# Software pipelining of the affine layernorm block and double buffering of the state recurrence block

A Trainium2 kernel in raw Bass, reviewed for correctness before it was run.

## The reference

~~~python
import numpy as np
import jax
import jax.numpy as jnp
def _softmax(x, axis=-1):
    return jax.nn.softmax(x, axis=axis)
def _gelu(x):
    return jax.nn.gelu(x, approximate=True)
def _silu(x):
    return jax.nn.silu(x)
def _sigmoid(x):
    return jax.nn.sigmoid(x)
def _layernorm(x, axis=-1, eps=1e-05):
    m = jnp.mean(x, axis=axis, keepdims=True)
    v = jnp.var(x, axis=axis, keepdims=True)
    return (x - m) / jnp.sqrt(v + eps)
def _scatter_add(tgt, idx, src, axis=0):
    return tgt.at[idx].add(src)
def _segment_sum(src, seg, n):
    return jax.ops.segment_sum(src, seg, n)
kernel_name = 'mk_early_fusion_d2_tok_img256_r4_f450c7'
def setup_inputs(seed: int=0):
    np.random.seed(seed)
    _w = jnp.asarray
    def _rec_inputs():
        import jax
        import jax.numpy as jnp
        _rk = jax.random.key(seed)
        x = -7.10856e-05 + 0.999911 * jax.random.normal(jax.random.fold_in(_rk, 1), (8, 64, 128, 64), jnp.float32)
        txt = -0.000161634 + 0.479995 * jax.random.normal(jax.random.fold_in(_rk, 2), (8, 32, 64), jnp.float32)
        return (x, txt)
    x, txt = _rec_inputs()
    def _L0_tok_setup():
        import jax, jax.numpy as jnp
        import numpy as np
        PATCH_LEN = 16
        STRIDE = 8
        PAD = 8
        key = jax.random.key(seed)
        k1, k2 = jax.random.split(key)
        x = jax.random.normal(k1, (32, 64, 128, 64), dtype=jnp.float32)
        in_feat = 64 * (PATCH_LEN // 2 + 1) * 2
        W = jax.random.normal(k2, (64, in_feat), dtype=jnp.float32) * 0.02
        return {'x': x, 'W': W}
    _L0_tok_all = _L0_tok_setup()
    _L0_tok_in = {k: v for k, v in _L0_tok_all.items() if k in ('W',)}
    del _L0_tok_all
    def _L0_attn_setup():
        import jax, jax.numpy as jnp
        import numpy as np
        HEADS = 8
        key = jax.random.key(seed)
        k1, k2, k3 = jax.random.split(key, 3)
        b, n, d = (4, 512, 64)
        x = jax.random.normal(k1, (b, n, d), dtype=jnp.float32)
        w_qkv = jax.random.normal(k2, (d, 3 * d), dtype=jnp.float32) * d ** (-0.5)
        b_qkv = jnp.zeros((3 * d,), dtype=jnp.float32)
        w_out = jax.random.normal(k3, (d, d), dtype=jnp.float32) * d ** (-0.5)
        b_out = jnp.zeros((d,), dtype=jnp.float32)
        return {'x': x, 'w_qkv': w_qkv, 'b_qkv': b_qkv, 'w_out': w_out, 'b_out': b_out}
    _L0_attn_all = _L0_attn_setup()
    _L0_attn_in = {k: v for k, v in _L0_attn_all.items() if k in ('w_qkv', 'b_qkv', 'w_out', 'b_out')}
    del _L0_attn_all
    def _L0_ffn_setup():
        import jax, jax.numpy as jnp
        import numpy as np
        B, S, H, F, E, K = (8, 1024, 64, 128, 16, 2)
        EPS = 1e-05
        key = jax.random.key(seed)
        ks = jax.random.split(key, 9)
        sc = 0.02
        return {'x': jax.random.normal(ks[0], (B, S, H), dtype=jnp.float32), 'gate_w': jax.random.normal(ks[1], (H, E), dtype=jnp.float32) * sc, 'gate_b': jnp.zeros((E,), dtype=jnp.float32), 'w1': jax.random.normal(ks[2], (E, H, F), dtype=jnp.float32) * sc, 'b1': jnp.zeros((E, F), dtype=jnp.float32), 'w2': jax.random.normal(ks[3], (E, F, H), dtype=jnp.float32) * sc, 'b2': jnp.zeros((E, H), dtype=jnp.float32), 'gamma': jnp.ones((H,), dtype=jnp.float32), 'beta': jnp.zeros((H,), dtype=jnp.float32)}
    _L0_ffn_all = _L0_ffn_setup()
    _L0_ffn_in = {k: v for k, v in _L0_ffn_all.items() if k in ('gate_w', 'gate_b', 'w1', 'b1', 'w2', 'b2', 'gamma', 'beta')}
    del _L0_ffn_all
    def _L1_attn_setup():
        import jax, jax.numpy as jnp
        import numpy as np
        U_DECAY = 0.97
        X_DECAY = 0.97
        LN_EPS = 1e-05
        L1_EPS = 1e-12
        def _ln(x):
            m = jnp.mean(x, axis=-1, keepdims=True)
            v = jnp.mean((x - m) ** 2, axis=-1, keepdims=True)
            return (x - m) * jax.lax.rsqrt(v + LN_EPS)
        key = jax.random.key(seed)
        k0, k1, k2, k3 = jax.random.split(key, 4)
        B, T, d, n = (8, 64, 64, 256)
        embeddings = jax.random.normal(k0, (B, T, d), dtype=jnp.float32)
        E = jax.random.normal(k1, (d, n), dtype=jnp.float32) / n ** 0.5
        Dx = jax.random.normal(k2, (n, d), dtype=jnp.float32) / d ** 0.5
        Dy = jax.random.normal(k3, (n, d), dtype=jnp.float32) / d ** 0.5
        return {'embeddings': embeddings, 'E': E, 'Dx': Dx, 'Dy': Dy}
    _L1_attn_all = _L1_attn_setup()
    _L1_attn_in = {k: v for k, v in _L1_attn_all.items() if k in ('E', 'Dx', 'Dy')}
    del _L1_attn_all
    def _L1_ffn_setup():
        import jax, jax.numpy as jnp
        import numpy as np
        B, S, D, H, E, K = (8, 2048, 64, 256, 8, 2)
        key = jax.random.key(seed)
        ks = jax.random.split(key, 7)
        s_in = 1.0 / np.sqrt(D)
        s_hid = 1.0 / np.sqrt(H)
        return {'x': jax.random.normal(ks[0], (B, S, D), dtype=jnp.float32), 'Wg': jax.random.uniform(ks[1], (E, D), jnp.float32, -s_in, s_in), 'bg': jax.random.uniform(ks[2], (E,), jnp.float32, -s_in, s_in), 'W1': jax.random.uniform(ks[3], (E, H, D), jnp.float32, -s_in, s_in), 'b1': jax.random.uniform(ks[4], (E, H), jnp.float32, -s_in, s_in), 'W2': jax.random.uniform(ks[5], (E, D, H), jnp.float32, -s_hid, s_hid), 'b2': jax.random.uniform(ks[6], (E, D), jnp.float32, -s_hid, s_hid)}
    _L1_ffn_all = _L1_ffn_setup()
    _L1_ffn_in = {k: v for k, v in _L1_ffn_all.items() if k in ('Wg', 'bg', 'W1', 'b1', 'W2', 'b2')}
    del _L1_ffn_all
    return {'x': x, 'txt': txt, 'L0_tok_W': _L0_tok_in['W'], 'L0_attn_w_qkv': _L0_attn_in['w_qkv'], 'L0_attn_b_qkv': _L0_attn_in['b_qkv'], 'L0_attn_w_out': _L0_attn_in['w_out'], 'L0_attn_b_out': _L0_attn_in['b_out'], 'L0_ffn_gate_w': _L0_ffn_in['gate_w'], 'L0_ffn_gate_b': _L0_ffn_in['gate_b'], 'L0_ffn_w1': _L0_ffn_in['w1'], 'L0_ffn_b1': _L0_ffn_in['b1'], 'L0_ffn_w2': _L0_ffn_in['w2'], 'L0_ffn_b2': _L0_ffn_in['b2'], 'L0_ffn_gamma': _L0_ffn_in['gamma'], 'L0_ffn_beta': _L0_ffn_in['beta'], 'L1_attn_E': _L1_attn_in['E'], 'L1_attn_Dx': _L1_attn_in['Dx'], 'L1_attn_Dy': _L1_attn_in['Dy'], 'L1_ffn_Wg': _L1_ffn_in['Wg'], 'L1_ffn_bg': _L1_ffn_in['bg'], 'L1_ffn_W1': _L1_ffn_in['W1'], 'L1_ffn_b1': _L1_ffn_in['b1'], 'L1_ffn_W2': _L1_ffn_in['W2'], 'L1_ffn_b2': _L1_ffn_in['b2']}
def reference(x, txt, L0_tok_W, L0_attn_w_qkv, L0_attn_b_qkv, L0_attn_w_out, L0_attn_b_out, L0_ffn_gate_w, L0_ffn_gate_b, L0_ffn_w1, L0_ffn_b1, L0_ffn_w2, L0_ffn_b2, L0_ffn_gamma, L0_ffn_beta, L1_attn_E, L1_attn_Dx, L1_attn_Dy, L1_ffn_Wg, L1_ffn_bg, L1_ffn_W1, L1_ffn_b1, L1_ffn_W2, L1_ffn_b2):
    import jax
    import jax.numpy as jnp
    def _L0_tok_ref(x, W):
        import jax, jax.numpy as jnp
        import numpy as np
        PATCH_LEN = 16
        STRIDE = 8
        PAD = 8
        B, C, T, V = x.shape
        xp = jnp.pad(x, ((0, 0), (0, 0), (0, PAD), (0, 0)), mode='edge')
        Tp = T + PAD
        N = (Tp - PATCH_LEN) // STRIDE + 1
        idx = jnp.arange(N)[:, None] * STRIDE + jnp.arange(PATCH_LEN)[None, :]
        patches = xp[:, :, idx, :]
        patches = jnp.transpose(patches, (0, 4, 2, 3, 1))
        xf = jnp.fft.rfft(patches, axis=-2, norm='ortho')
        F = xf.shape[-2]
        x_real = xf.real.reshape(B, V, N, F * C)
        x_imag = xf.imag.reshape(B, V, N, F * C)
        x_emb = jnp.concatenate([x_real, x_imag], axis=-1)
        x_emb = x_emb @ W.T
        return x_emb.reshape(B, V * N, -1)
    def _L0_attn_ref(x, w_qkv, b_qkv, w_out, b_out):
        import jax, jax.numpy as jnp
        import numpy as np
        HEADS = 8
        b, n, d = x.shape
        h = HEADS
        dh = d // h
        scale = d ** (-0.5)
        qkv = x @ w_qkv + b_qkv
        q, k, v = jnp.split(qkv, 3, axis=-1)
        to_heads = lambda t: t.reshape(b, n, h, dh).transpose(0, 2, 1, 3)
        q, k, v = (to_heads(q), to_heads(k), to_heads(v))
        dots = jnp.einsum('bhid,bhjd->bhij', q, k) * scale
        attn = jax.nn.softmax(dots, axis=-1)
        out = jnp.einsum('bhij,bhjd->bhid', attn, v)
        out = out.transpose(0, 2, 1, 3).reshape(b, n, d)
        return out @ w_out + b_out
    def _L0_ffn_ref(x, gate_w, gate_b, w1, b1, w2, b2, gamma, beta):
        import jax, jax.numpy as jnp
        import numpy as np
        B, S, H, F, E, K = (8, 1024, 64, 128, 16, 2)
        EPS = 1e-05
        gate_logits = x @ gate_w + gate_b
        topk_vals, topk_idx = jax.lax.top_k(gate_logits, K)
        topk_w = jax.nn.softmax(topk_vals, axis=-1)
        h = jax.nn.relu(jnp.einsum('bsh,ehf->bsef', x, w1) + b1)
        expert_out = jnp.einsum('bsef,efh->bseh', h, w2) + b2
        sel = jnp.take_along_axis(expert_out, topk_idx[:, :, :, None], axis=2)
        moe = jnp.sum(topk_w[..., None] * sel, axis=2)
        y = x + moe
        mu = jnp.mean(y, axis=-1, keepdims=True)
        var = jnp.var(y, axis=-1, keepdims=True)
        return (y - mu) / jnp.sqrt(var + EPS) * gamma + beta
    def _L1_attn_ref(embeddings, E, Dx, Dy):
        import jax, jax.numpy as jnp
        import numpy as np
        U_DECAY = 0.97
        X_DECAY = 0.97
        LN_EPS = 1e-05
        L1_EPS = 1e-12
        def _ln(x):
            m = jnp.mean(x, axis=-1, keepdims=True)
            v = jnp.mean((x - m) ** 2, axis=-1, keepdims=True)
            return (x - m) * jax.lax.rsqrt(v + LN_EPS)
        B, T, d = embeddings.shape
        n = E.shape[1]
        def step(carry, v_prev):
            x_state, rho = carry
            x_update = jax.nn.relu(v_prev @ Dx.T)
            x_t = X_DECAY * x_state + x_update
            x_t = x_t / jnp.maximum(jnp.sum(jnp.abs(x_t), axis=-1, keepdims=True), L1_EPS)
            a_star = jnp.einsum('bdn,bn->bd', rho, x_t)
            y_core = _ln(a_star) @ Dy.T
            y_t = jax.nn.relu(y_core) * jax.nn.relu(x_t)
            v_star = _ln(y_t @ E.T)
            rho_t = U_DECAY * rho + _ln(v_prev)[:, :, None] * x_t[:, None, :]
            return ((x_t, rho_t), v_star)
        x0 = jnp.zeros((B, n), dtype=embeddings.dtype)
        rho0 = jnp.zeros((B, d, n), dtype=embeddings.dtype)
        _, vs = jax.lax.scan(step, (x0, rho0), jnp.swapaxes(embeddings, 0, 1))
        return jnp.swapaxes(vs, 0, 1)
    def _L1_ffn_ref(x, Wg, bg, W1, b1, W2, b2):
        import jax, jax.numpy as jnp
        import numpy as np
        B, S, D, H, E, K = (8, 2048, 64, 256, 8, 2)
        gate_scores = jnp.einsum('bsd,ed->bse', x, Wg) + bg
        topk_scores, topk_idx = jax.lax.top_k(gate_scores, K)
        topk_probs = jax.nn.softmax(topk_scores, axis=-1)
        combine = jnp.sum(topk_probs[..., None] * jax.nn.one_hot(topk_idx, E, dtype=x.dtype), axis=-2)
        out = jnp.zeros_like(x)
        for e in range(E):
            h = jax.nn.relu(jnp.einsum('bsd,hd->bsh', x, W1[e]) + b1[e])
            y = jnp.einsum('bsh,dh->bsd', h, W2[e]) + b2[e]
            out = out + combine[..., e:e + 1] * y
        return out
    h = _L0_tok_ref(x, L0_tok_W)
    h = jnp.concatenate([h, txt], axis=1)
    h = h + _L0_attn_ref(_layernorm(h, axis=-1), L0_attn_w_qkv, L0_attn_b_qkv, L0_attn_w_out, L0_attn_b_out)
    h = h + _L0_ffn_ref(_layernorm(h, axis=-1), L0_ffn_gate_w, L0_ffn_gate_b, L0_ffn_w1, L0_ffn_b1, L0_ffn_w2, L0_ffn_b2, L0_ffn_gamma, L0_ffn_beta)
    h = h + _L1_attn_ref(_layernorm(h, axis=-1), L1_attn_E, L1_attn_Dx, L1_attn_Dy)
    h = h + _L1_ffn_ref(_layernorm(h, axis=-1), L1_ffn_Wg, L1_ffn_bg, L1_ffn_W1, L1_ffn_b1, L1_ffn_W2, L1_ffn_b2)
    return h
_drawn_inputs = setup_inputs
def setup_inputs(seed=0):
    import zlib
    import numpy as np
    out = dict(_drawn_inputs(seed))
    spreads = {'L0_attn_b_qkv': (0.0, 0.1),
     'L0_attn_b_out': (0.0, 0.1),
     'L0_ffn_gate_b': (0.0, 0.1),
     'L0_ffn_b1': (0.0, 0.703),
     'L0_ffn_b2': (0.0, 0.1),
     'L0_ffn_gamma': (1.0, 0.2),
     'L0_ffn_beta': (0.0, 0.1)}
    factors = {'L0_ffn_w1': 4.185, 'L0_ffn_w2': 2.896, 'L1_ffn_b1': 4.857, 'L1_ffn_b2': 3.869}
    for name, (base, spread) in spreads.items():
        noise = np.random.default_rng([zlib.crc32(name.encode()), seed]).standard_normal(out[name].shape)
        drawn = base * np.exp(spread * noise) if base else spread * noise
        out[name] = jnp.asarray(drawn.astype(out[name].dtype))
    for name, factor in factors.items():
        out[name] = (out[name] * factor).astype(out[name].dtype)
    return out
~~~

## The kernel before

This version passed the check below.

Parts that the change does not touch are left out, as marked.

~~~python
from contextlib import ExitStack
import numpy as np
import concourse.bass as bass
from concourse import mybir
from concourse.alu_op_type import AluOpType as ALU
F32 = mybir.dt.float32
BF16 = mybir.dt.bfloat16
U32 = mybir.dt.uint32
ACT = mybir.ActivationFunctionType
AX = mybir.AxisListType
P = 128
B, C, T, V, D = 8, 64, 128, 64, 64
STRIDE, PATCH = 8, 16
WIN = T // STRIDE
TXT = 32
TOK = V * WIN
SEQ = TOK + TXT
NT = -(-SEQ // P)
FULL = SEQ // P
CH = SEQ // 3
NC = SEQ // CH
HEADS, DH = 8, 8
QUAD = 4
HG = HEADS // QUAD
PARTS = 3
KS = PARTS * PARTS * DH
KPAD = 96
KMAX = KPAD + PARTS
LN_EPS = 1e-5
DECAY = 0.97
NN = 256
L1_EPS = 1e-12
EINS = 16
PAIRS = [(0, 0), (0, 1), (1, 0), (0, 2), (2, 0), (1, 1)]
GK = len(PAIRS) * EINS
# ... lines 36 to 62 left out
class Program:
    def __init__(self, nc, ctx, arg, const, out):
        self.nc, self.ctx, self.arg, self.const, self.out = nc, ctx, arg, const, out
        self.hid = ctx.enter_context(nc.sbuf_tensor("hid", [P, B, NT, D], F32))
        self.eye = ctx.enter_context(nc.sbuf_tensor("eye", [P, P], F32))
        self.eye_bf = ctx.enter_context(nc.sbuf_tensor("eye_bf", [P, P], BF16))
        self.eps = ctx.enter_context(nc.sbuf_tensor("eps", [P, NT], F32))
        self.minus_half = ctx.enter_context(nc.sbuf_tensor("minus_half", [P, NT], F32))
        self.qk_scr = nc.dram_tensor("qk_scr", (B, 2, HEADS, PARTS, DH, SEQ), BF16, kind="Internal").ap()
        self.v_scr = nc.dram_tensor("v_scr", (B, P, NT * HEADS * 32), F32, kind="Internal").ap()
        self.sum_scr = nc.dram_tensor("sum_scr", (B, P, HG * SEQ), F32, kind="Internal").ap()
        self.max_scr = nc.dram_tensor("max_scr", (B, PARTS, HEADS * FULL + HG, P), BF16, kind="Internal").ap()
        self.sems, self.sem_ctx = [], ExitStack()
    def sem(self, name):
        self.sems.append(self.sem_ctx.enter_context(self.nc.semaphore(name)))
        return self.sems[-1]
    def software_dma_sem(self, name):
        return self.ctx.enter_context(self.nc.semaphore(name))
# ... lines 81 to 88 left out
def tokens_stage(g):
# ... lines 90 to 97 left out
    NR = 2 * (PATCH // 2 + 1)
    with ExitStack() as c:
        sb = lambda n, s, d=F32: c.enter_context(nc.sbuf_tensor(n, s, d))
# ... lines 101 to 105 left out
        p_fold = c.enter_context(nc.psum_tensor("p_fold", [P, 512], F32))
        p_tok = c.enter_context(nc.psum_tensor("p_tok", [P, 512], F32))
        p_turn = c.enter_context(nc.psum_tensor("p_turn", [P, 4, 2, D], F32))
# ... lines 109 to 178 left out
def wait_alone(engine, sem, value, alone):
    engine.wait_ge(sem, value)
    engine.sem_inc(alone, 1)
def layernorm_stats(nc, dve, n, src, st, mv, sems):
    stats_done, moments_done, rstd_done, alone = sems
    for t in range(NT):
        nc.vector.bn_stats(st[:, t, :], src(t)).then_inc(stats_done, 1)
    wait_alone(dve, stats_done, NT * (n + 1), alone)
    for t in range(NT):
        nc.vector.bn_aggr(mv[:, t, 0:2], st[:, t, :]).then_inc(moments_done, 1)
def layernorm_apply(nc, dve, n, src, dst, mv, sems, rows_done, twice=False):
    dve.wait_ge(sems[2], 2 * n + 2)
    for t in range(NT):
        rows = src(t) if not twice else src(t).unsqueeze(1).to_broadcast([P, 2, D])
        nc.vector.tensor_scalar(dst(t), rows, mv[:, t, 0:1], mv[:, t, 2:3], ALU.subtract, ALU.mult)\
            .then_inc(rows_done, 1)
def layernorm_dve(nc, dve, n, src, dst, st, mv, sems, rows_done):
    layernorm_stats(nc, dve, n, src, st, mv, sems)
    layernorm_apply(nc, dve, n, src, dst, mv, sems, rows_done)
def layernorm_pool(g, pool, n, mv, sems):
    nc = g.nc
    stats_done, moments_done, rstd_done, alone = sems
    pool.wait_ge(moments_done, NT * (n + 1))
    nc.gpsimd.tensor_tensor(mv[:, :, 3], mv[:, :, 1], g.eps[:, :], ALU.add).then_inc(rstd_done, 1)
    pool.wait_ge(rstd_done, 2 * n + 1)
    nc.gpsimd.tensor_tensor(mv[:, :, 2], mv[:, :, 3], g.minus_half[:, :], ALU.pow).then_inc(rstd_done, 1)
def project_stage(g):
# ... lines 206 to 213 left out
    with ExitStack() as c:
        sb = lambda n, s, d=F32: c.enter_context(nc.sbuf_tensor(n, s, d))
        ps = lambda n, s: c.enter_context(nc.psum_tensor(n, s, F32))
# ... lines 217 to 258 left out
        def _(dve):
            dve.wait_ge(set_up, 5 + HEADS)
            def stats(b):
                layernorm_stats(nc, dve, b, lambda t: hid[:, b, t, :], st, mv, ln)
            def norm(b):
                dve.wait_ge(turned, b)
                layernorm_apply(nc, dve, b, lambda t: hid[:, b, t, :], lambda t: xn[:, t, :], mv, ln, normed)
# ... lines 266 to 301 left out
        def _(pe):
            pe.wait_ge(w_in, 32)
            with pe.Fori(0, B) as b:
                pe.wait_ge(xT_ready, b)
                for t in range(NT):
                    wait_alone(pe, normed, NT * b + t + 1, pe_alone)
                    last = nc.tensor.transpose(p_turn[0:D, t // 3, (t % 3) * P:(t % 3) * P + P], xn[:, t, :], g.eye[:])
                last.then_inc(turned, 1)
# ... lines 310 to 323 left out
def attend_stage(g):
    nc = g.nc
    NSUM = HG * NC
    UNITS = FULL * 2 + 1
    NU = NSUM * UNITS
# ... lines 329 to 331 left out
    NCH = len(chunks)
    MROWS = HEADS * FULL + HG
    GROUPS = [[n * UNITS + 2 * j, n * UNITS + 2 * j + 1] if j < FULL else [n * UNITS + 2 * j]
              for n in range(NSUM) for j in range(FULL + 1)]
    ERING = 6
# ... lines 337 to 345 left out
    with ExitStack() as c:
        sb = lambda n, s, d=F32: c.enter_context(nc.sbuf_tensor(n, s, d))
        ps = lambda n, s: c.enter_context(nc.psum_tensor(n, s, F32))
# ... lines 349 to 363 left out
        def pad_rows(do, engine, s):
            flat = lambda st, lo, hi: st[s][lo:hi, :, :].rearrange("p h t -> p (h t)").bitcast(U32)
            for n, (rows, value) in enumerate(((flat(q_st, 64, KPAD), 0), (flat(k_st, 64, KPAD), 0), (flat(k_st, KPAD, P), 0x3F803F80))):
                if n:
                    engine.wait_ge(set_up[s], n)
                do.memset(rows, value).then_inc(set_up[s], 1)
        def load_half(sp, b, s, quad):
            heads = slice(quad * QUAD, quad * QUAD + QUAD)
# ... lines 372 to 380 left out
        HALF_IN = 16 * (PARTS + PARTS * PARTS)
# ... lines 382 to 429 left out
        MAX_IN = 16 * (PARTS + HG)
# ... lines 431 to 564 left out
def join_stage(g):
# ... lines 566 to 571 left out
    W = HEADS * 32
    with ExitStack() as c:
        sb = lambda n, s, d=F32: c.enter_context(nc.sbuf_tensor(n, s, d))
        ps = lambda n, s: c.enter_context(nc.psum_tensor(n, s, F32))
# ... lines 576 to 605 left out
        def _(pe):
            pe.wait_ge(w_in, 32)
            with pe.Fori(0, B // 2) as i:
                for s in range(2):
                    b = 2 * i + s
                    pe.wait_ge(sums_in[s], 16 * i + 16)
                    pe.wait_ge(scaled, 2 * b)
                    for t in range(NT):
                        for quad in range(HG):
# ... lines 615 to 621 left out
                    for a in range(3):
                        wait_alone(pe, scaled, 2 * b + (1 if a < 2 else 2), pe_alone)
                        wait_alone(pe, back_copied, 3 * b + a, pe_alone)
                        for t in range(3 * a, 3 * a + 3):
                            last = nc.tensor.transpose(p_back[0:D, 0, (t % 3) * P:(t % 3) * P + P],
# ... lines 627 to 643 left out
        def _(dve):
            dve.wait_ge(set_up, 4)
            with dve.Fori(0, B) as b:
# ... lines 647 to 651 left out
                nc.vector.tensor_tensor(att[:, 0:FULL, :, :].rearrange("p t h d -> p (t h) d"),
                                        p_full[:, :, :, 0:DH].rearrange("p t h d -> p (t h) d"),
                                        inv[:, 0:FULL, :].rearrange("p t h -> p (t h)").unsqueeze(2)
                                        .to_broadcast([P, FULL * HEADS, DH]), ALU.mult).then_inc(scaled, 1)
                nc.vector.tensor_tensor(att[0:TXT, FULL, :, :], p_last_h[:, :, 0:DH],
                                        inv[0:TXT, FULL, :].unsqueeze(2).to_broadcast([TXT, HEADS, DH]), ALU.mult).then_inc(scaled, 1)
                dve.wait_ge(projected, b + 1)
                nc.vector.tensor_tensor(hid[:, b, 0:FULL, :].rearrange("p t d -> p (t d)"),
                                        hid[:, b, 0:FULL, :].rearrange("p t d -> p (t d)"), p_out[:, 0, :], ALU.add).then_inc(added, 1)
                nc.vector.tensor_tensor(hid[0:TXT, b, FULL, :], hid[0:TXT, b, FULL, :], p_out[0:TXT, 1, 0:D], ALU.add).then_inc(added, 1)
def split_parts(nc, eng, value, part, rest, done, count):
    nc.vector.tensor_copy(part[0], value).then_inc(done, 1)
# ... lines 664 to 669 left out
def gate_block(g, pre, E, gate_w, gate_b, keep, x12_all, x13_all, cT_all):
# ... lines 671 to 679 left out
    with ExitStack() as c:
        sb = lambda n, s, d=F32: c.enter_context(nc.sbuf_tensor(pre + n, s, d))
        ps = lambda n, s: c.enter_context(nc.psum_tensor(pre + n, s, F32))
# ... lines 683 to 722 left out
        def _(pe):
            pe.wait_ge(w_in, 48)
            with pe.Fori(0, B) as b:
                pe.wait_ge(xT_ready, b)
                wait_alone(pe, normed, NT * b + NT, pe_alone)
                for t in range(NT):
                    last = nc.tensor.transpose(p_turn[:, t // 3, (t % 3) * P:(t % 3) * P + P],
# ... lines 730 to 736 left out
                pe.wait_ge(stacked, len(PAIRS) * (b + 1))
                wait_alone(pe, c_kept, 2 * b, pe_alone)
                for t in range(NT):
                    last = nc.tensor.transpose(p_ct[t // FULL][:, (t % FULL) * P:(t % FULL) * P + P],
# ... lines 741 to 769 left out
        def _(dve):
            dve.wait_ge(w_in, 48)
            def stats(b):
                layernorm_stats(nc, dve, b, lambda t: hid[:, b, t, :], st, mv, ln)
            def norm(b):
                dve.wait_ge(turned, b)
                if keep is not None:
                    dve.wait_ge(kept, b)
                layernorm_apply(nc, dve, b, lambda t: hid[:, b, t, :], lambda t: xn[:, t, :, :], mv, ln, normed, twice=True)
            def choose(b):
                wide = lambda v: v.unsqueeze(2).to_broadcast([P, NT, E])
                dve.wait_ge(logits_done, b + 1)
                nc.vector.tensor_tensor(logit[:, :, :], p_log[:, :, :], gb[:, :].unsqueeze(1).to_broadcast([P, NT, E]),
                                        ALU.add).then_inc(step, 1)
                wait_alone(dve, step, 10 * b + 1, ln[3])
                for t in range(NT):
# ... lines 786 to 792 left out
                dve.wait_ge(gap_exp, b + 1)
                nc.vector.tensor_scalar(den[:, :], gap_e[:, :], 1.0, None, ALU.add).then_inc(step, 1)
                dve.wait_ge(step, 10 * b + 3)
                nc.vector.reciprocal(w1[:, :], den[:, :]).then_inc(step, 1)
# ... lines 797 to 800 left out
                dve.wait_ge(step, 10 * b + 6)
                nc.vector.tensor_tensor(w2[:, :], gap_e[:, :], w1[:, :], ALU.mult).then_inc(step, 1)
                nc.vector.tensor_tensor(is1[:, :, :], is1[:, :, :], wide(w1[:, :]), ALU.mult).then_inc(step, 1)
                dve.wait_ge(step, 10 * b + 8)
                nc.vector.tensor_tensor(is2[:, :, :], is2[:, :, :], wide(w2[:, :]), ALU.mult).then_inc(step, 1)
                dve.wait_ge(step, 10 * b + 9)
                nc.vector.tensor_tensor(cw[:, :, :], is1[:, :, :], is2[:, :, :], ALU.add).then_inc(step, 1)
                dve.wait_ge(step, 10 * b + 10)
                dve.wait_ge(stacked, len(PAIRS) * b)
# ... lines 810 to 817 left out
def experts_block(g, pre, E, H, w1_arg, b1_arg, w2_arg, b2_arg, turned_weights, x12_all, x13_all, cT_all, acc, send):
    nc = g.nc
    HALVES = H // P
    HID = E * HALVES
    ALL = NC * HID
    ZR, RR, HR = 3, 4, 6
    AHEAD = 4
# ... lines 825 to 830 left out
    with ExitStack() as c:
        sb = lambda n, s, d=F32: c.enter_context(nc.sbuf_tensor(pre + n, s, d))
        ps = lambda n, s: c.enter_context(nc.psum_tensor(pre + n, s, F32))
# ... lines 834 to 852 left out
        N_IN = 3 + len(PAIRS) + (2 * E + 1 if turned_weights else 3)
        with ExitStack() as c2:
            sb2 = lambda n, s, d=F32: c2.enter_context(nc.sbuf_tensor(pre + n, s, d))
# ... lines 856 to 858 left out
            if turned_weights:
                w1_raw = sb2("w1_raw", [P, E, HALVES, 2, D])
                w2_raw = sb2("w2_raw", [P, E // 2, H])
                WQ = HID + HID // 2
            block = c2.enter_context(nc.Block())
            @block.sync
            def _(sp):
                sp.dma_start(pick[:], g.const["pick"]).then_inc(w_in, 16)
                sp.dma_start(part_of[:], g.const["part_of"]).then_inc(w_in, 16)
                sp.dma_start(b1_row[:], b1_arg.rearrange("e (f h) -> (e f) h", h=P)).then_inc(w_in, 16)
# ... lines 869 to 901 left out
            def _(dve):
# ... lines 903 to 919 left out
                dve.wait_ge(split, 10)
                nc.vector.tensor_scalar(b2_sel[:, :], b2_part[0][:, :], part_of[:, 0:1], None, ALU.mult).then_inc(split, 1)
                for i in range(1, PARTS):
                    dve.wait_ge(split, 10 + i)
                    nc.vector.scalar_tensor_tensor(b2_sel[:, :], b2_part[i][:, :], part_of[:, i:i + 1], b2_sel[:, :],
                                                   ALU.mult, ALU.add).then_inc(split, 1)
                dve.wait_ge(split, 10 + PARTS)
                nc.vector.tensor_copy(b2s[:, :], b2_sel[:, :])
# ... lines 928 to 937 left out
        def _(pe):
            def cols(rows, b, a):
                return rows[:, b, a * CH:a * CH + CH]
            def first(b, m):
# ... lines 942 to 948 left out
            def spread_gates(b, m):
                if tile_of(m)[2]:
                    return
                for j in (m, m + 1):
                    a, e, _ = tile_of(j)
                    pe.wait_ge(weighted, ALL * b + max(j - 1, 0))
                    nc.tensor.matmul(p_c[:, e % 2, 0:CH], pick_bf[:, e, :], cols(cT_all, b, a), start=True, stop=True)\
                        .then_inc(spread, 1)
            def second(b, m):
                a, k = divmod(m, HID)
                if k == 0:
                    wait_alone(pe, sum_copied, NC * b + max(a - 1, 0), pe_alone)
                    nc.tensor.matmul(p_y[0:D, a % 2, 0:CH], b2s[:, :], cols(cT_all, b, a), start=True, stop=False,
                                     skip_group_check=True)
# ... lines 963 to 968 left out
            with pe.Fori(0, B) as b:
# ... lines 970 to 976 left out
                for r in range(3):
                    pe.wait_ge(sum_copied, NC * b + NC)
                    wait_alone(pe, added, 6 * b + 2 * r, pe_alone)
                    for t in range(3 * r, 3 * r + 3):
                        last = nc.tensor.transpose(p_t[:, t % 3, :, :].rearrange("p q d -> p (q d)"), yT[:, t * P:t * P + P], g.eye[:])
# ... lines 982 to 999 left out
        def _(dve):
            with dve.Fori(0, B) as b:
                for m in range(ALL):
                    a, e, f = tile_of(m)
                    dve.wait_ge(relu_done, ALL * b + m + 1)
                    dve.wait_ge(spread, NC * E * b + a * E + e + 1)
                    dve.wait_ge(summed, ALL * b + max(m - HR + 1, 0))
                    nc.vector.tensor_tensor(hidden[:, m % HR, :], raw[:, m % RR, :], p_c[:, e % 2, 0:CH], ALU.mult)\
                        .then_inc(weighted, 1)
                for r in range(3):
                    rows = acc[:, b, 3 * r:3 * r + 3, :]
                    dve.wait_ge(y_turned, 3 * b + r + 1)
                    for q in range(2):
                        if q:
                            dve.wait_ge(added, 6 * b + 2 * r + 1)
                        nc.vector.tensor_tensor(rows, rows, p_t[:, :, q, :], ALU.add).then_inc(added, 1)
def affine_block(g, pre, xn_all, gamma_arg, beta_arg):
    nc, hid = g.nc, g.hid
    ln = [g.sem(pre + n) for n in ("stats", "moments", "rstd", "alone")]
    w_in, normed, step = g.sem(pre + "w_in"), g.sem(pre + "normed"), g.sem(pre + "step")
    with ExitStack() as c:
        sb = lambda n, s, d=F32: c.enter_context(nc.sbuf_tensor(pre + n, s, d))
        st, mv, y = sb("st", [P, NT, 6]), sb("mv", [P, NT, 4]), sb("y", [P, NT, D])
        gamma, beta = sb("gamma", [P, D]), sb("beta", [P, D])
        block = c.enter_context(nc.Block())
        @block.sync
        def _(sp):
            sp.dma_start(gamma[:, :], gamma_arg.rearrange("(a d) -> a d", a=1).to_broadcast([P, D])).then_inc(w_in, 16)
            sp.dma_start(beta[:, :], beta_arg.rearrange("(a d) -> a d", a=1).to_broadcast([P, D])).then_inc(w_in, 16)
        @block.gpsimd
        def _(pool):
            with pool.Fori(0, B) as b:
                layernorm_pool(g, pool, b, mv, ln)
        @block.vector
        def _(dve):
            dve.wait_ge(w_in, 32)
            wide = lambda v: v[:, :].unsqueeze(1).to_broadcast([P, NT, D])
            with dve.Fori(0, B) as b:
                layernorm_dve(nc, dve, b, lambda t: xn_all[:, b, t, :], lambda t: y[:, t, :], st, mv, ln, normed)
                dve.wait_ge(normed, NT * b + NT)
                nc.vector.tensor_tensor(y[:, :, :], y[:, :, :], wide(gamma), ALU.mult).then_inc(step, 1)
                dve.wait_ge(step, 4 * b + 1)
                nc.vector.tensor_tensor(y[:, :, :], y[:, :, :], wide(beta), ALU.add).then_inc(step, 1)
                dve.wait_ge(step, 4 * b + 2)
                nc.vector.tensor_tensor(hid[:, b, 0:FULL, :], hid[:, b, 0:FULL, :], y[:, 0:FULL, :], ALU.add).then_inc(step, 1)
                nc.vector.tensor_tensor(hid[0:TXT, b, FULL, :], hid[0:TXT, b, FULL, :], y[0:TXT, FULL, :], ALU.add).then_inc(step, 1)
                dve.wait_ge(step, 4 * b + 4)
def drive_block(g, u_all, vn_all, level):
    nc, hid, arg = g.nc, g.hid, g.arg
    ln = [[g.sem(f"h_{n}{k}") for n in ("stats", "moments", "rstd", "alone")] for k in range(2)]
    w_in, w_turned, w_ready, set_up = g.sem("h_w_in"), g.sem("h_w_turned"), g.sem("h_w_ready"), g.sem("h_set_up")
    normed, normed_again, turned, vT_ready = g.sem("h_normed"), g.sem("h_normed_again"), g.sem("h_turned"), g.sem("h_vT_ready")
    driven, relu_done, picked, summed, pe_alone = g.sem("h_driven"), g.sem("h_relu"), g.sem("h_picked"), g.sem("h_summed"), g.sem("h_pe_alone")
    added = g.sem("h_added")
    with ExitStack() as c:
        sb = lambda n, s, d=F32: c.enter_context(nc.sbuf_tensor("h_" + n, s, d))
        ps = lambda n, s: c.enter_context(nc.psum_tensor("h_" + n, s, F32))
        st, mv, v = sb("st", [P, NT, 6]), sb("mv", [P, NT, 4]), sb("v", [P, NT, D])
        st2, mv2 = sb("st2", [P, NT, 6]), sb("mv2", [P, NT, 4])
        vT = sb("vT", [P, NT * P])
        dx, dxT = sb("dx", [P, 2, D]), sb("dxT", [P, 2, P])
        column = sb("column", [P, B, B])
        col = sb("col", [P, B])
        u = sb("u", [P, 2, SEQ])
        p_turn = ps("p_turn", [P, 2, 512])
        p_u = ps("p_u", [P, 3, 512])
        p_sum = ps("p_sum", [P, 3, 512])
        block = c.enter_context(nc.Block())
        @block.sync
        def _(sp):
            sp.dma_start(dx[:], arg["L1_attn_Dx"].rearrange("(a n) d -> n a d", a=2)).then_inc(w_in, 16)
            sp.dma_start(column[:], g.const["column"].to_broadcast([P, B, B])).then_inc(w_in, 16)
        @block.gpsimd
        def _(pool):
            nc.gpsimd.memset(vT[D:P, :], 0.0).then_inc(set_up, 1)
            pool.wait_ge(set_up, 1)
            nc.gpsimd.memset(dxT[D:P, :, :], 0.0).then_inc(set_up, 1)
            with pool.Fori(0, B) as b:
                layernorm_pool(g, pool, b, mv, ln[0])
                layernorm_pool(g, pool, b, mv2, ln[1])
        @block.tensor
        def _(pe):
# ... lines 1082 to 1087 left out
            with pe.Fori(0, B) as b:
                wait_alone(pe, normed, NT * b + NT, pe_alone)
                wait_alone(pe, vT_ready, 3 * b, pe_alone)
                for a in range(3):
                    wait_alone(pe, vT_ready, 3 * b + max(a - 1, 0), pe_alone)
                    for t in range(3 * a, 3 * a + 3):
                        last = nc.tensor.transpose(p_turn[0:D, a % 2, t % 3 * P:t % 3 * P + P], v[:, t, :], g.eye[:])
# ... lines 1095 to 1101 left out
                pe.wait_ge(relu_done, 2 * NC * b + 2 * NC)
                pe.wait_ge(picked, b + 1)
                pe.wait_ge(added, b)
                for f in range(2):
# ... lines 1106 to 1110 left out
        def _(act):
            with act.Fori(0, B) as b:
# ... lines 1113 to 1121 left out
                act.wait_ge(relu_done, 2 * NC * b + 2 * NC)
                nc.scalar.copy(u_all[:, b, :, :], u[:, :, :])
        @block.vector
        def _(dve):
# ... lines 1126 to 1129 left out
            def first_norm(b):
                layernorm_stats(nc, dve, b, lambda t: hid[:, b, t, :], st, mv, ln[0])
            def first_apply(b):
                dve.wait_ge(turned, 3 * b)
                layernorm_apply(nc, dve, b, lambda t: hid[:, b, t, :], lambda t: v[:, t, :], mv, ln[0], normed)
                wait_alone(dve, normed, NT * b + NT, ln[0][3])
                layernorm_stats(nc, dve, b, lambda t: v[:, t, :], st2, mv2, ln[1])
            def second_apply(b):
                layernorm_apply(nc, dve, b, lambda t: v[:, t, :], lambda t: vn_all[:, b, t, :], mv2, ln[1], normed_again)
                dve.wait_ge(normed_again, NT * b + NT)
            def pick_column(b):
                dve.wait_ge(summed, b)
                nc.vector.tensor_copy(col[:, :], column[:, b, :]).then_inc(picked, 1)
            def add_sums(b):
                dve.wait_ge(summed, b + 1)
                nc.vector.tensor_tensor(level[0:B, :].rearrange("p (a n) -> p a n", a=NC), level[0:B, :].rearrange("p (a n) -> p a n", a=NC),
                                        p_sum[0:B, :, 0:CH], ALU.add).then_inc(added, 1)
                dve.wait_ge(added, b + 1)
            first_norm(0)
# ... lines 1149 to 1158 left out
def level_block(g, level, rate):
    nc = g.nc
    done = g.sem("i_done")
    G = DECAY / L1_EPS
    with ExitStack() as c:
        sb = lambda n, s, d=F32: c.enter_context(nc.sbuf_tensor("i_" + n, s, d))
        small, scaled, total = sb("small", [B, SEQ]), sb("scaled", [B, SEQ]), sb("total", [B, SEQ + 1])
        block = c.enter_context(nc.Block())
        @block.vector
        def _(dve):
            U = level[0:B, :]
            nc.vector.tensor_scalar(scaled[:, :], U, 1.0 / L1_EPS, 1.0, ALU.mult, ALU.min).then_inc(done, 1)
            nc.vector.memset(total[:, 0:1], 0.0).then_inc(done, 1)
            dve.wait_ge(done, 2)
            nc.vector.tensor_scalar(small[:, :], scaled[:, :], 1.0, G, ALU.is_lt, ALU.mult).then_inc(done, 1)
            dve.wait_ge(done, 3)
            nc.vector.tensor_tensor_scan(total[:, 1:SEQ + 1], small[:, :], scaled[:, :], 0.0, ALU.mult, ALU.add).then_inc(done, 1)
            dve.wait_ge(done, 4)
            nc.vector.tensor_scalar(total[:, 1:SEQ + 1], total[:, 1:SEQ + 1], 1.0, None, ALU.min).then_inc(done, 1)
            dve.wait_ge(done, 5)
            nc.vector.scalar_tensor_tensor(scaled[:, :], total[:, 0:SEQ], DECAY, U, ALU.mult, ALU.add).then_inc(done, 1)
            dve.wait_ge(done, 6)
            nc.vector.tensor_scalar(scaled[:, :], scaled[:, :], L1_EPS, None, ALU.max).then_inc(done, 1)
            dve.wait_ge(done, 7)
            nc.vector.reciprocal(rate[:, :], scaled[:, :]).then_inc(done, 1)
            dve.wait_ge(done, 8)
def state_block(g, u_all, rate):
    nc = g.nc
    row_in, picked, spread, decayed, scaled, scanned, pe_alone = (g.sem("j_" + n) for n in
                                                        ("row_in", "picked", "spread", "decayed", "scaled", "scanned", "pe_alone"))
    with ExitStack() as c:
        sb = lambda n, s, d=F32: c.enter_context(nc.sbuf_tensor("j_" + n, s, d))
        rows = sb("rows", [B, B, P])
        row = sb("row", [B, 2, P])
        decay = sb("decay", [P, SEQ])
        ru = sb("ru", [P, 2, SEQ])
        p_r = c.enter_context(nc.psum_tensor("j_p_r", [P, 2, 4, 512], F32))
        block = c.enter_context(nc.Block())
        @block.sync
        def _(sp):
            sp.dma_start(rows[:], g.const["rows"]).then_inc(row_in, 16)
        @block.tensor
        def _(pe):
            with pe.Fori(0, B // 2) as i:
                for s in range(2):
                    b = 2 * i + s
                    wait_alone(pe, scaled, 4 * i, pe_alone)
                    wait_alone(pe, picked, b + 1, pe_alone)
                    for a in range(NC):
                        last = nc.tensor.matmul(p_r[:, s, a, 0:CH], row[:, s, :], rate[:, a * CH:a * CH + CH], start=True, stop=True)
                    last.then_inc(spread, 1)
        @block.scalar
        def _(act):
            with act.Fori(0, B // 2) as i:
                for s in range(2):
                    b = 2 * i + s
                    act.wait_ge(scaled, 2 * b + 2)
                    act.wait_ge(scanned, 2 * b)
                    nc.scalar.mul(decay[:, :].rearrange("p (a n) -> p a n", a=NC), p_r[:, s, 0:NC, 0:CH], DECAY).then_inc(decayed, 1)
        @block.vector
        def _(dve):
            dve.wait_ge(row_in, 16)
            with dve.Fori(0, B // 2) as i:
                for s in range(2):
                    b = 2 * i + s
                    dve.wait_ge(spread, 2 * i)
                    nc.vector.tensor_copy(row[:, s, :], rows[:, b, :]).then_inc(picked, 1)
                    dve.wait_ge(spread, b + 1)
                    dve.wait_ge(decayed, b)
                    for f in range(2):
                        nc.vector.tensor_tensor(ru[:, f, :].rearrange("p (a n) -> p a n", a=NC),
                                                u_all[:, b, f, :].rearrange("p (a n) -> p a n", a=NC),
                                                p_r[:, s, 0:NC, 0:CH], ALU.mult).then_inc(scaled, 1)
                    dve.wait_ge(scaled, 2 * b + 2)
                    dve.wait_ge(decayed, b + 1)
                    for f in range(2):
                        nc.vector.tensor_tensor_scan(u_all[:, b, f, :], decay[:, :], ru[:, f, :], 0.0, ALU.mult, ALU.add)\
                            .then_inc(scanned, 1)
                    dve.wait_ge(scanned, 2 * b + 2)
def pieces():
    out = []
    for lo in range(0, SEQ, 512):
        hi = min(lo + 512, SEQ)
        for s in range(NT):
            at = max(lo, s * P)
            if at < hi:
                out.append((s, at, hi - at))
    return out
def recall_block(g, x_all, vn_all, aT_all):
    nc = g.nc
    parts = pieces()
    NPC = len(parts)
    d_in, set_up = g.sem("k_d_in"), g.sem("k_set_up")
    x_ready, vn_ready = g.sem("k_x_ready"), g.sem("k_vn_ready")
    alike, masked, recalled, copied = g.sem("k_alike"), g.sem("k_masked"), g.sem("k_recalled"), g.sem("k_copied")
    R = 3
    assert NPC % R == 0
    with ExitStack() as c:
        sb = lambda n, s, d=F32: c.enter_context(nc.sbuf_tensor("k_" + n, s, d))
        ps = lambda n, s: c.enter_context(nc.psum_tensor("k_" + n, s, F32))
        x = sb("x", [P, 2, 2, SEQ])
        vn = sb("vn", [P, 2, NT, D])
        decay = sb("decay", [P, SEQ])
        pm = sb("pm", [P, R, 512])
        p_s = ps("p_s", [P, R, 512])
        p_a = ps("p_a", [D, 3, 512])
        block = c.enter_context(nc.Block())
        bank_end = [max(i for i, (_, at, n) in enumerate(parts) if at // 512 == k) for k in range(3)]
        @block.sync
        def _(sp):
            sp.dma_start(decay[:], g.const["decay"]).then_inc(d_in, 16)
        @block.gpsimd
        def _(pool):
# ... lines 1272 to 1297 left out
        def _(dve):
            dve.wait_ge(d_in, 16)
            with dve.Fori(0, B) as b:
                for k, (s, at, n) in enumerate(parts):
                    rows = min(P, SEQ - s * P)
                    dve.wait_ge(alike, NPC * b + k + 1)
                    dve.wait_ge(recalled, NPC * b + max(k - R + 1, 0))
                    nc.vector.tensor_tensor(pm[0:rows, k % R, 0:n], p_s[0:rows, k % R, 0:n],
                                            decay[0:rows, at - s * P:at - s * P + n], ALU.mult).then_inc(masked, 1)
        @block.tensor
        def _(pe):
            def score(b, slot, k):
                s, at, n = parts[k]
                rows = min(P, SEQ - s * P)
                pe.wait_ge(masked, NPC * b + max(k - R + 1, 0))
                for f in range(2):
                    last = nc.tensor.matmul(p_s[0:rows, k % R, 0:n], x[:, slot, f, s * P:s * P + rows],
                                            x[:, slot, f, at:at + n], start=(f == 0), stop=(f == 1))
                last.then_inc(alike, 1)
            def weigh(b, slot, k):
                s, at, n = parts[k]
                rows = min(P, SEQ - s * P)
                bank = at // 512
                if k in (0, bank_end[0] + 1, bank_end[1] + 1):
                    pe.wait_ge(copied, 3 * b)
                pe.wait_ge(masked, NPC * b + k + 1)
                nc.tensor.matmul(p_a[:, bank, at % 512:at % 512 + n], vn[0:rows, slot, s, :], pm[0:rows, k % R, 0:n],
                                 start=(s == 0), stop=(k == bank_end[bank]), skip_group_check=True).then_inc(recalled, 1)
            with pe.Fori(0, B // 2) as i:
# ... lines 1327 to 1335 left out
def answer_block(g, x_all, aT_all):
# ... lines 1337 to 1341 left out
    with ExitStack() as c:
        sb = lambda n, s, d=F32: c.enter_context(nc.sbuf_tensor("l_" + n, s, d))
        ps = lambda n, s: c.enter_context(nc.psum_tensor("l_" + n, s, F32))
# ... lines 1345 to 1371 left out
        def _(pe):
# ... lines 1373 to 1379 left out
            def turn_sums(b):
                pe.wait_ge(aT_ready, b + 1)
                wait_alone(pe, normed, NT * b, pe_alone)
                for t in range(NT):
                    last = nc.tensor.transpose(a_of(t), aT[:, t * P:t * P + P], g.eye[0:D, 0:D])
                last.then_inc(a_turned, 1)
            def answer(b, more):
                wait_alone(pe, normed, NT * b + NT, pe_alone)
                for a in range(3):
                    wait_alone(pe, laT_ready, 3 * b + a, pe_alone)
                    for t in range(3 * a, 3 * a + 3):
                        last = nc.tensor.transpose(p_la[0:D, 0, t % 3 * P:t % 3 * P + P], la[:, t, :], g.eye[:])
# ... lines 1392 to 1400 left out
                pe.wait_ge(gated, 2 * NC * b + 2 * NC)
                wait_alone(pe, normed2, NT * b, pe_alone)
                for t in range(NT):
                    for f in range(2):
# ... lines 1405 to 1428 left out
        def _(dve):
# ... lines 1430 to 1437 left out
            def gate(b):
                for k in range(2 * NC):
# ... lines 1440 to 1443 left out
                    nc.vector.scalar_tensor_tensor(yT[:, f, cols], p_y[:, k % 3, 0:CH], 0.0, x_all[:, b, f, cols],
                                                   ALU.max, ALU.mult).then_inc(gated, 1)
            def second_stats(b):
                dve.wait_ge(answered, b + 1)
                layernorm_stats(nc, dve, b, v_of, st2, mv2, ln[1])
            def second_apply(b):
                layernorm_apply(nc, dve, b, v_of, lambda t: vs[:, t, :], mv2, ln[1], normed2)
                dve.wait_ge(normed2, NT * b + NT)
                nc.vector.tensor_tensor(hid[:, b, :, :], hid[:, b, :, :], vs[:, :, :], ALU.add).then_inc(added, 1)
                dve.wait_ge(added, b + 1)
            first_norm(0)
# ... lines 1455 to 1464 left out
def memory_stage(g):
    nc = g.nc
    with ExitStack() as c:
        sb = lambda n, s, d=F32: c.enter_context(nc.sbuf_tensor(n, s, d))
        x_all = sb("m_x_all", [P, B, 2, SEQ])
        with ExitStack() as c2:
            vn_all = c2.enter_context(nc.sbuf_tensor("m_vn_all", [P, B, NT, D], F32))
            with ExitStack() as c3:
                level = c3.enter_context(nc.sbuf_tensor("m_level", [B, SEQ], F32))
                rate = c3.enter_context(nc.sbuf_tensor("m_rate", [B, SEQ], F32))
# ... lines 1475 to 1477 left out
            aT_all = c2.enter_context(nc.sbuf_tensor("m_aT_all", [D, B, SEQ], F32))
            recall_block(g, x_all, vn_all, aT_all)
            answer_block(g, x_all, aT_all)
def experts0_stage(g):
    nc, arg = g.nc, g.arg
    with ExitStack() as c:
        sb = lambda n, s, d=F32: c.enter_context(nc.sbuf_tensor(n, s, d))
        xn_all = sb("d_xn_all", [P, B, NT, D])
        with ExitStack() as c2:
            x12_all, x13_all = (c2.enter_context(nc.sbuf_tensor(n, [P, B, SEQ], BF16)) for n in ("d_x12_all", "d_x13_all"))
            cT_all = c2.enter_context(nc.sbuf_tensor("d_cT_all", [GK, B, SEQ], BF16))
# ... lines 1489 to 1492 left out
def experts1_stage(g):
    nc, arg = g.nc, g.arg
    with ExitStack() as c:
        x12_all, x13_all = (c.enter_context(nc.sbuf_tensor(n, [P, B, SEQ], BF16)) for n in ("n_x12_all", "n_x13_all"))
        cT_all = c.enter_context(nc.sbuf_tensor("n_cT_all", [GK, B, SEQ], BF16))
# ... lines 1498 to 1508 left out
STAGES = [tokens_stage, project_stage, attend_stage, join_stage, experts0_stage, memory_stage, experts1_stage]
_INS = ["x", "txt", "L0_tok_W", "L0_attn_w_qkv", "L0_attn_b_qkv", "L0_attn_w_out", "L0_attn_b_out",
# ... lines 1511 to 1513 left out
def kernel(**inputs):
# ... lines 1515 to 1518 left out
    for name in _INS:
        a = np.ascontiguousarray(inputs[name])
        arrays[f"in_{name}"] = a
        arg[name] = nc.dram_tensor(f"in_{name}", a.shape, mybir.dt.from_np(a.dtype), kind="ExternalInput").ap()
    for name, a in shape_constants().items():
        arrays[f"const_{name}"] = a
        const[name] = nc.dram_tensor(f"const_{name}", a.shape, mybir.dt.from_np(a.dtype), kind="ExternalInput").ap()
    out = nc.dram_tensor("out", (B, SEQ, D), F32, kind="ExternalOutput").ap()
# ... lines 1527 to 1530 left out
~~~

## The change

The affine block now computes the layernorm statistics of batch b+1 before finishing batch b, so that the Pool engine's rstd work overlaps the gamma, beta and residual adds on Vector. The state block gives `decay` and `ru` two slots each. It issues the next batch's scaling ahead of the current batch's scans, so that the PE spread and the ScalarE decay multiply run behind Vector work. Waits that are redundant in the new order are dropped from the PE and ScalarE streams.

~~~diff
--- before.py
+++ after.py
@@ -1033,18 +1033,29 @@
         @block.vector
         def _(dve):
             dve.wait_ge(w_in, 32)
             wide = lambda v: v[:, :].unsqueeze(1).to_broadcast([P, NT, D])
-            with dve.Fori(0, B) as b:
-                layernorm_dve(nc, dve, b, lambda t: xn_all[:, b, t, :], lambda t: y[:, t, :], st, mv, ln, normed)
+            def stats(b):
+                layernorm_stats(nc, dve, b, lambda t: xn_all[:, b, t, :], st, mv, ln)
+            def norm(b):
+                layernorm_apply(nc, dve, b, lambda t: xn_all[:, b, t, :], lambda t: y[:, t, :], mv, ln, normed)
+            def finish(b):
                 dve.wait_ge(normed, NT * b + NT)
                 nc.vector.tensor_tensor(y[:, :, :], y[:, :, :], wide(gamma), ALU.mult).then_inc(step, 1)
                 dve.wait_ge(step, 4 * b + 1)
                 nc.vector.tensor_tensor(y[:, :, :], y[:, :, :], wide(beta), ALU.add).then_inc(step, 1)
                 dve.wait_ge(step, 4 * b + 2)
                 nc.vector.tensor_tensor(hid[:, b, 0:FULL, :], hid[:, b, 0:FULL, :], y[:, 0:FULL, :], ALU.add).then_inc(step, 1)
                 nc.vector.tensor_tensor(hid[0:TXT, b, FULL, :], hid[0:TXT, b, FULL, :], y[0:TXT, FULL, :], ALU.add).then_inc(step, 1)
                 dve.wait_ge(step, 4 * b + 4)
+            stats(0)
+            with dve.Fori(0, B - 1) as b:
+                norm(b)
+                wait_alone(dve, normed, NT * b + NT, ln[3])
+                stats(b + 1)
+                finish(b)
+            norm(B - 1)
+            finish(B - 1)
 def drive_block(g, u_all, vn_all, level):
     nc, hid, arg = g.nc, g.hid, g.arg
     ln = [[g.sem(f"h_{n}{k}") for n in ("stats", "moments", "rstd", "alone")] for k in range(2)]
     w_in, w_turned, w_ready, set_up = g.sem("h_w_in"), g.sem("h_w_turned"), g.sem("h_w_ready"), g.sem("h_set_up")
@@ -1189,10 +1200,10 @@
     with ExitStack() as c:
         sb = lambda n, s, d=F32: c.enter_context(nc.sbuf_tensor("j_" + n, s, d))
         rows = sb("rows", [B, B, P])
         row = sb("row", [B, 2, P])
-        decay = sb("decay", [P, SEQ])
-        ru = sb("ru", [P, 2, SEQ])
+        decay = sb("decay", [P, 2, SEQ])
+        ru = sb("ru", [P, 2, 2, SEQ])
         p_r = c.enter_context(nc.psum_tensor("j_p_r", [P, 2, 4, 512], F32))
         block = c.enter_context(nc.Block())
         @block.sync
         def _(sp):
@@ -1201,9 +1212,8 @@
         def _(pe):
             with pe.Fori(0, B // 2) as i:
                 for s in range(2):
                     b = 2 * i + s
-                    wait_alone(pe, scaled, 4 * i, pe_alone)
                     wait_alone(pe, picked, b + 1, pe_alone)
                     for a in range(NC):
                         last = nc.tensor.matmul(p_r[:, s, a, 0:CH], row[:, s, :], rate[:, a * CH:a * CH + CH], start=True, stop=True)
                     last.then_inc(spread, 1)
@@ -1212,30 +1222,42 @@
             with act.Fori(0, B // 2) as i:
                 for s in range(2):
                     b = 2 * i + s
                     act.wait_ge(scaled, 2 * b + 2)
-                    act.wait_ge(scanned, 2 * b)
-                    nc.scalar.mul(decay[:, :].rearrange("p (a n) -> p a n", a=NC), p_r[:, s, 0:NC, 0:CH], DECAY).then_inc(decayed, 1)
+                    nc.scalar.mul(decay[:, s, :].rearrange("p (a n) -> p a n", a=NC), p_r[:, s, 0:NC, 0:CH], DECAY).then_inc(decayed, 1)
         @block.vector
         def _(dve):
+            def pick(b, s):
+                nc.vector.tensor_copy(row[:, s, :], rows[:, b, :]).then_inc(picked, 1)
+            def scale(b, s):
+                dve.wait_ge(spread, b + 1)
+                for f in range(2):
+                    nc.vector.tensor_tensor(ru[:, s, f, :].rearrange("p (a n) -> p a n", a=NC),
+                                            u_all[:, b, f, :].rearrange("p (a n) -> p a n", a=NC),
+                                            p_r[:, s, 0:NC, 0:CH], ALU.mult).then_inc(scaled, 1)
+            def scan(b, s):
+                dve.wait_ge(scaled, 2 * b + 2)
+                for f in range(2):
+                    nc.vector.tensor_tensor_scan(u_all[:, b, f, :], decay[:, s, :], ru[:, s, f, :], 0.0, ALU.mult, ALU.add)\
+                        .then_inc(scanned, 1)
             dve.wait_ge(row_in, 16)
-            with dve.Fori(0, B // 2) as i:
+            pick(0, 0)
+            pick(1, 1)
+            scale(0, 0)
+            with dve.Fori(0, B // 2 - 1) as i:
                 for s in range(2):
                     b = 2 * i + s
-                    dve.wait_ge(spread, 2 * i)
-                    nc.vector.tensor_copy(row[:, s, :], rows[:, b, :]).then_inc(picked, 1)
-                    dve.wait_ge(spread, b + 1)
-                    dve.wait_ge(decayed, b)
-                    for f in range(2):
-                        nc.vector.tensor_tensor(ru[:, f, :].rearrange("p (a n) -> p a n", a=NC),
-                                                u_all[:, b, f, :].rearrange("p (a n) -> p a n", a=NC),
-                                                p_r[:, s, 0:NC, 0:CH], ALU.mult).then_inc(scaled, 1)
-                    dve.wait_ge(scaled, 2 * b + 2)
+                    dve.wait_ge(scanned, 2 * b)
+                    scale(b + 1, 1 - s)
                     dve.wait_ge(decayed, b + 1)
-                    for f in range(2):
-                        nc.vector.tensor_tensor_scan(u_all[:, b, f, :], decay[:, :], ru[:, f, :], 0.0, ALU.mult, ALU.add)\
-                            .then_inc(scanned, 1)
-                    dve.wait_ge(scanned, 2 * b + 2)
+                    pick(b + 2, s)
+                    scan(b, s)
+            dve.wait_ge(scanned, 2 * (B - 2))
+            scale(B - 1, 1)
+            for b in (B - 2, B - 1):
+                dve.wait_ge(decayed, b + 1)
+                scan(b, b % 2)
+            dve.wait_ge(scanned, 2 * B)
 def pieces():
     out = []
     for lo in range(0, SEQ, 512):
         hi = min(lo + 512, SEQ)
~~~

## The check

The check is the build for the chip, then a run in the instruction-level simulator with its race detector on. The run must end, and the outputs must be finite and agree with the reference within bounds. The ways it can end:

A. it passes
B. a data race: two accesses to the same memory (SBUF, PSUM or DRAM) that nothing orders, a PSUM bank conflict among them
C. a semaphore race: a wait that different increments can meet, or an increment or clear that is not ordered with a wait and can change what the wait sees
D. deadlock or hang: instructions wait on each other for ever, whether the build finds the cycle, the simulator stops, or the run times out
E. NaN or inf turns up in an output or on the way
F. wrong values: finite, but they differ from the reference by more than the check allows
G. a read of memory that was never written or still holds another tile's data, or an access out of bounds
H. the build refuses the kernel: no space, an operand or instruction that the hardware rules do not allow, or a check of the builder such as low-precision accumulation
I. the chip stops the program with an error

## The review, before the run

**State block, the riskiest part, because two guards were removed.** Write b = 2i+s. The Vector order is pick 0, pick 1, scale 0. For b = 0..5 it is then: wait `scanned` ≥ 2b, scale b+1, wait `decayed` ≥ b+1, pick b+2, scan b. The tail is scale 7, scan 6, scan 7.

- **`p_r[:, s]`, PE rewrite for b+2.** PE no longer waits on `scaled` and has only `wait_alone(pe, picked, b + 1, pe_alone)`, which means `picked` ≥ b+3 for batch b+2. `pick(b + 2, s)` sits behind `dve.wait_ge(decayed, b + 1)`, so ScalarE has finished reading slot s. ScalarE itself started only after `scaled` ≥ 2b+2, so both Vector reads of slot s are also complete. Closed transitively.
- **PSUM banks.** Each slot has its own four banks. ScalarE reads slot s only after scale b is done, while Vector's scale b+1 reads slot 1-s. Scale b+2 needs `spread` ≥ b+3, hence pick b+2, hence `decayed` ≥ b+1. No two engines meet in one bank.
- **`decay[:, s]`, ScalarE rewrite for b against scan b-2.** The direct `scanned` wait is gone. ScalarE waits `scaled` ≥ 2b+2, and scale b was issued behind `scanned` ≥ 2(b-1), the total after scan b-2. For b=2 that is 2, after scan 0. For b=7 the tail waits `2 * (B - 2)` = 12, after scan 5. Closed.
- **`ru[:, 1-s]`.** Scale b+1 overwrites what scan b-1 read, and `scanned` ≥ 2b covers it. Scan b's read of `ru[:, s]` is covered by `scaled` ≥ 2b+2.
- **`row[:, s]`.** Pick b+2 overwrites the weights of matmul b. Scale b already waited `spread` ≥ b+1.
- **`u_all`.** Scan b writes batch b after `scaled` shows that scale b has read it. Scale b+1 touches another batch.
- **Scan b reading `decay[:, s]`.** The `decayed` wait precedes the pick, and the scan follows on the same engine.

**Counts.** Picks are 2+6 = 8, and PE asks up to 8. Scales are 1+6+1 = 8, so `scaled` reaches 16 and ScalarE asks 16. Scans are 6+2, so `scanned` reaches 16 = 2B. `decayed` reaches 8. Every semaphore is raised by one engine in order.

**Deadlock.** Scale b+1 needs pick b+1, issued in trip b-1 or the prologue. `decayed` b+1 needs scale b, also issued earlier. No cycle.

**Affine block.**
- `mv`: the next batch's `bn_aggr` overwrites columns that `norm(b)` reads. `wait_alone(dve, normed, NT * b + NT, ln[3])` stands before `stats(b + 1)`.
- Pool's reads for b finished before `rstd_done` 2b+2, which `norm(b)` waited for. Pool writes columns 2 and 3 for b+1 only after `moments_done` 9(b+2), after `norm(b)` is complete.
- `st`: the aggregations of b preceded Pool's `moments_done` wait, hence `rstd_done`, hence `norm(b)`.
- `y`: `norm(b+1)` follows `step` ≥ 4b+4. The multiply by gamma waits on `normed`.
- Trips: Vector does stats 0, then seven trips with stats 1..7, then norm and finish 7. Pool's eight trips match: `moments_done` 72, `rstd_done` 16, `step` 32.
- The extra increment of `ln[3]` comes from Vector, its only writer, and no shown line waits on it.

**Shapes, bounds and space.** Dynamic indices peak at `rows` 7, `u_all` 6 in the loop and `xn_all` 7, all within B=8. The extra slots cost 4224 + 8448 bytes per partition. With `hid`, `m_x_all`, `m_vn_all`, `level` and `rate`, the live total is about 144 KiB. The Trainium skill's page "SBUF — State Buffer" gives roughly 208 KiB usable.

**Numerics.** The arithmetic and its operands are unchanged.

**Least trust:** ScalarE's write of `decay`, whose order against the older scan now rests on a chain through `scaled`. Every link of that chain is present.

Chances: A 91, B 4, C 1, D 1, E 0.5, F 1, G 0.5, H 1, I 0.

Forecast: A.

## The result

The version passed the check.

## Which parts matter

Each of these was run through the same check:

- the change without its part at lines 1047 to 1047 (from `def drive_block(g, u_all, vn_all, level):`) of the kernel before: deadlocked ("DeadlockException: Deadlock detected! / simulate(): machine quiescent with 6 timeline(s) still parked — deadlock: /   core 0 I-10208: parked on SemWait { wait: SyncWait { sync_type: semaphore, id: 214, ant_name: Some("f_moments"), wait_mode: sem_ge_reg, wait_value: None, wait_reg: Some("Pool_tmp_10205") }, receive_overhead_ns: 35 }")
- the change without its part at lines 1205 to 1205 (from `wait_alone(pe, scaled, 4 * i, pe_alone)`) of the kernel before: passed the check
- the change without its part at lines 1216 to 1237 (from `act.wait_ge(scanned, 2 * b)`) of the kernel before: was refused by the build ("ValueError: Input dims and shape must have the same length. input_dims = [["p"], ["a", "n"]], input_shape = [128, 2, 1056] /   line 1515, in build: stage(g) /   line 1487, in memory_stage: state_block(g, x_all, rate)")

## Why

**State block, write `b = 2 * i + s`.** Vector runs pick 0, pick 1, scale 0. For b = 0..5 it then waits `dve.wait_ge(scanned, 2 * b)`, scales b+1, waits `dve.wait_ge(decayed, b + 1)`, picks b+2 and scans b. The tail scales batch 7 and scans 6 and 7.

- **`decay[:, s]`.** ScalarE no longer waits on `scanned`. It waits `act.wait_ge(scaled, 2 * b + 2)`, so scale b is complete. Scale b was issued behind `scanned` ≥ 2(b-1), the total after scan b-2, which is the last reader of that slot. For b = 7 the tail's `dve.wait_ge(scanned, 2 * (B - 2))` asks 12, after scan 5. Moving `scale(b + 1, 1 - s)` above the `scanned` wait would take away the wait that orders the older scan's reads of `ru` before their overwrite (not run).
- **`p_r[:, s]`.** PE overwrites slot s for b+2 only after `picked` ≥ b+3. `pick(b + 2, s)` stands behind `decayed` ≥ b+1, so ScalarE has read the slot. ScalarE started only after both Vector reads. Putting the pick before the `decayed` wait would let PE write banks that ScalarE is reading (not run).
- **The dropped PE wait.** With `wait_alone(pe, scaled, 4 * i, pe_alone)` put back, the kernel also passed. Protection of the slot does not need it, because `picked` carries it. It does no harm either, because the scales it counts are issued before the pick that PE awaits.
- **`row[:, s]`.** Scale b waited `spread` ≥ b+1 before `pick(b + 2, s)` rewrites the row.
- **Counts.** Picks are 2 + 6 = 8. Scales are 1 + 6 + 1 = 8, so `scaled` ends at 16. Scans are 6 + 2, so `scanned` ends at 16 = `2 * B`.

**The new dimensions of `decay` and `ru`.** Without the rewritten ScalarE and Vector streams, the build refused the kernel with `input_shape = [128, 2, 1056]` against `[["p"], ["a", "n"]]`. The slot allocation and the indexing go together. That run says nothing about ordering.

**Affine block.** `wait_alone(dve, normed, NT * b + NT, ln[3])` stands before `stats(b + 1)`, so the new `bn_aggr` results cannot land on `mv` columns that `norm(b)` still reads. Removing that line would leave no wait on `normed` before the overwrite, but the `stats_done` wait inside `layernorm_stats`, on increments of later compute instructions of Vector, would still cover `norm(b)` (not run). `y` is free for `norm(b + 1)` because `finish(b)` ends with `dve.wait_ge(step, 4 * b + 4)`. Stats run once before the loop and seven times in it, which matches Pool's eight trips.

**The run without the driver lines.** In code order, each batch first needs Vector's `bn_aggr` increments of `moments_done`, then Pool's `pool.wait_ge(moments_done, NT * (n + 1))`, then the `rstd_done` increments that `norm` awaits. With the lines from `stats(0)` on left out, the three functions are defined and never called. Vector therefore never raises the semaphore, and Pool parks on `f_moments`. This is a missing producer and not a cycle. It shows that the driver is needed, not that its order is the only safe one. The message names one of six parked timelines. That the prefix is `f_` in `affine_block` is inferred, since the call is left out.

**Not settled.** No run removed the `scanned` wait, the `normed` wait or the `decayed` order alone. The safety of those places rests on the reading above and on the clean pass under the race detector. No timing is shown, so no gain is established.

## On a chip

Nothing shown ran on a chip, so speed and the real overlap of the engines stay open. The Trainium skill's page "PSUM — Partial Sum Buffer" says that two engines meeting in one bank and quadrant raise an error and can return wrong data; the code orders these accesses through `spread`, `scaled`, `decayed` and `picked`, and only the simulator's pass confirms it.

## The review in hindsight

The forecast was right. The deciding step was following the two removed guards through other semaphores: "Closed transitively" for `p_r`, and the chain from `scaled` back to `scanned` for `decay`, worked with b = 2 and b = 7, which includes the tail. The run with the PE wait restored agrees with the first of these.

The trip counts for the affine block (seven loop trips plus prologue and tail against Pool's eight) were also the right check, since the run without the driver stops exactly on `moments_done`.

One small flaw: the space estimate "about 144 KiB" is a little high. The listed tensors and the block's own buffers come to 143,360 bytes, or 140 KiB; `eye`, `eye_bf`, `eps` and `minus_half` add less than 1 KiB, and the conclusion is unaffected.

## What to carry to other kernels

When a change drops a direct wait from a software pipeline, find the chain that replaces it and check it at the first reuse of a slot and again in the tail. Where the slot is still reused, check that the semaphore that remains is raised behind a wait that covers the slot's last use, or by a later compute instruction of the engine that made that use; here restoring the PE wait made no difference to the check. When a loop body is split into a prologue, a loop and a tail, count the producer's calls against every trip of the engine that waits on them, because a missing producer parks that engine for ever.
